# A change to a kernel

A Trainium2 kernel in raw Bass. Each change is traced through the code before it is run; then its result is given, and at the end why.

## The reference

~~~python
import numpy as np
import jax
import jax.numpy as jnp
def _softmax(x, axis=-1):
    return jax.nn.softmax(x, axis=axis)
def _gelu(x):
    return jax.nn.gelu(x, approximate=True)
def _silu(x):
    return jax.nn.silu(x)
def _sigmoid(x):
    return jax.nn.sigmoid(x)
def _layernorm(x, axis=-1, eps=1e-5):
    m = jnp.mean(x, axis=axis, keepdims=True)
    v = jnp.var(x, axis=axis, keepdims=True)
    return (x - m) / jnp.sqrt(v + eps)
def _scatter_add(tgt, idx, src, axis=0):
    return tgt.at[idx].add(src)
def _segment_sum(src, seg, n):
    return jax.ops.segment_sum(src, seg, n)
kernel_name = 'mk_adj_resnorm_d1_adj_512_8ec49c'
def setup_inputs(seed: int = 0):
    np.random.seed(seed)
    _w = jnp.asarray
    def _rec_inputs():
        import jax
        import jax.numpy as jnp
        _gk = jax.random.key(seed)
        x = -0.0002928 + 1 * jax.random.normal(jax.random.fold_in(_gk, 1), (8, 2048, 512), jnp.float32)
        _a = jax.random.bernoulli(jax.random.fold_in(_gk, 2), 0.00390625, (8, 2048, 2048))
        adj = _a.astype(jnp.int32)
        return x, adj
    x, adj = _rec_inputs()
    def _L0_gnn_setup():
        import jax, jax.numpy as jnp
        import numpy as np
        ALPHA = 0.2
        def _leaky(x):
            return jnp.where(x >= 0, x, ALPHA * x)
        key = jax.random.key(seed)
        k1, k2, k3, k4 = jax.random.split(key, 4)
        B, N, F_in, F_out = (4, 2048, 512, 512)
        h = jax.random.normal(k1, (B, N, F_in), dtype=jnp.float32)
        W = jax.random.normal(k2, (F_in, F_out), dtype=jnp.float32) * 0.05
        a = jax.random.normal(k3, (2 * F_out, 1), dtype=jnp.float32) * 0.05
        adj = jax.random.randint(k4, (B, N, N), 0, 2, dtype=jnp.int32)
        return {'h': h, 'W': W, 'a': a, 'adj': adj}
    _L0_gnn_all = _L0_gnn_setup()
    _L0_gnn_in = {k: v for k, v in _L0_gnn_all.items() if k in ('W', 'a', )}
    del _L0_gnn_all
    return {
        "x": x,
        "adj": adj,
        "L0_gnn_W": _L0_gnn_in["W"],
        "L0_gnn_a": _L0_gnn_in["a"],
    }
def reference(x, adj, L0_gnn_W, L0_gnn_a):
    import jax
    import jax.numpy as jnp
    def _L0_gnn_ref(h, W, a, adj):
        import jax, jax.numpy as jnp
        import numpy as np
        ALPHA = 0.2
        def _leaky(x):
            return jnp.where(x >= 0, x, ALPHA * x)
        F_out = W.shape[1]
        Wh = jnp.matmul(h, W)
        Wh_sg = jax.lax.stop_gradient(Wh)
        a1 = a[:F_out, 0]
        a2 = a[F_out:, 0]
        s_i = Wh_sg @ a1
        s_j = Wh_sg @ a2
        e = _leaky(s_i[:, :, None] + s_j[:, None, :])
        e = jnp.where(adj > 0, e, jnp.float32(-9000000000000000.0))
        attention = jax.nn.softmax(e, axis=1)
        h_prime = jnp.einsum('bij,bjf->bif', attention, Wh)
        return _leaky(h_prime)
    x = _layernorm(x + _L0_gnn_ref(x, L0_gnn_W, L0_gnn_a, adj), axis=-1)
    return x
_drawn_inputs = setup_inputs
def setup_inputs(seed=0):
    import zlib
    import numpy as np
    out = dict(_drawn_inputs(seed))
    spreads = {}
    factors = {}
    for name, (base, spread) in spreads.items():
        noise = np.random.default_rng([zlib.crc32(name.encode()), seed]).standard_normal(out[name].shape)
        drawn = base * np.exp(spread * noise) if base else spread * noise
        out[name] = jnp.asarray(drawn.astype(out[name].dtype))
    for name, factor in factors.items():
        out[name] = (out[name] * factor).astype(out[name].dtype)
    return out
~~~

## The kernel

This version passes the check below. Parts that the changes do not touch are left out, as marked.

~~~python
import concourse.bass as bass
from concourse import mybir
from contextlib import ExitStack
def graph_attention_resnorm(nc, x, adj, w, a, out):
    f32, f16, bf16, i32 = mybir.dt.float32, mybir.dt.float16, mybir.dt.bfloat16, mybir.dt.int32
    ALU, ACT, AX = mybir.AluOpType, mybir.ActivationFunctionType, mybir.AxisListType
    P = 128
    B, N, D = x.shape
    KT = D // P
    STEPS = N // P
    GT = 4
    GROUPS = STEPS // GT
    IT = STEPS // GT
    PAIR = 2
# ... lines 15 to 22 stand in the diff
    MASKED = -float(2 ** 53)
    SHIFT = 10.0
    TOP = float(2 ** 14)
    TINY = 1e-30
    CAST, TURN, RECT, SCORE, SPLIT = 8, 6, 6, 5, 4
    x_rows = x.rearrange("b (t p) d -> b t p d", p=P)
    out_rows = out.rearrange("b (t p) d -> b p t d", p=P)
    adj_rows = adj.rearrange("b (t p) j -> b p t j", p=P)
    w_rows = w.rearrange("(t p) f -> p t f", p=P)
    a_rows = a.rearrange("(s f) o -> s (f o)", s=2)
    ctx = ExitStack()
    with ctx:
        def sb(name, shape, dt=f32):
            return ctx.enter_context(nc.sbuf_tensor(name, shape, dt))
        def pb(name, shape, dt=f32):
            return ctx.enter_context(nc.psum_tensor(name, shape, dt))
        def sem(name):
            return ctx.enter_context(nc.semaphore(name))
        adj_sb = sb("adj_sb", [P, RING, CR, PAIR * P], i32)
        mask = sb("mask", [P, 2, STEPS, PAIR * P], bf16)
        score = sb("score", [P, 2, N])
        prob_hi = sb("prob_hi", [P, 2 * GT, N], f16)
        prob_lo = sb("prob_lo", [P, 2 * GT, N], f16)
        val_hi = sb("val_hi", [P, 2 * GT, D], f16)
# ... lines 47 to 55 stand in the diff
        w_lo = sb("w_lo", [P, KT, D], f16)
        wa = sb("wa", [P, 2, D])
        si = sb("si", [P, N])
        si_next = sb("si_next", [P, N])
        diag = sb("diag", [P, GT, P])
        ident = sb("ident", [P, P])
        ident_b = sb("ident_b", [P, P], bf16)
        ones = sb("ones", [P, P])
        junk_d = sb("junk_d", [P, 2, D], bf16)
        junk_a = sb("junk_a", [P, 2, D], bf16)
        s1 = sb("s1", [P, STEPS])
        s2_next = sb("s2_next", [P, STEPS])
# ... lines 68 to 74 stand in the diff
        negm = sb("negm", [P, 2])
# ... lines 76 to 86 stand in the diff
        turned = pb("turned", [P, N], bf16)
        proj = pb("proj", [P, D])
        aux = pb("aux", [P, D])
        main = [pb(f"main{k}", [P, D]) for k in range(IT)]
# ... lines 91 to 99 stand in the diff
        setup_act = sem("setup_act")
        setup_pe = sem("setup_pe")
        cast_done = sem("cast_done")
        turn_done = sem("turn_done")
        score_done = sem("score_done")
        rect_done = sem("rect_done")
        leaky_done = sem("leaky_done")
        negm_done = sem("negm_done")
        exp_done = sem("exp_done")
# ... lines 109 to 113 left out
        xlo_done = sem("xlo_done")
# ... lines 115 to 120 left out
        hrect_done = sem("hrect_done")
        hscaled_done = sem("hscaled_done")
        hleaky_done = sem("hleaky_done")
        resid_done = sem("resid_done")
        bn_part = sem("bn_part")
        bn_done = sem("bn_done")
        rstd_part = sem("rstd_part")
        rstd_done = sem("rstd_done")
        norm_done = sem("norm_done")
        sums_vec = sem("sums_vec")
        sums_act = sem("sums_act")
        diag_done = sem("diag_done")
        spread_done = sem("spread_done")
        spread_read = sem("spread_read")
        scale_part = sem("scale_part")
        scale_done = sem("scale_done")
        switched = sem("switched")
# ... lines 138 to 140 left out
        LEAD = {s.name: 1 for s in (hleaky_done, main_done, bn_done, hscaled_done, rstd_part, norm_done, resid_done)}
        LEAD.update({s.name: 16 for s in stored})
        def lead(eng, *sems):
            for s in sems:
                eng.sem_inc(s, LEAD[s.name])
        def wait(eng, s, b, per_batch, count):
            v = b * per_batch + count + (LEAD.get(s.name, 0) if per_batch else 0)
            if not isinstance(v, int) or v > 0:
                eng.wait_ge(s, v)
        def part(eng):
            eng.sem_inc(passed, 1)
# ... lines 152 to 182 stand in the diff
                        k = CS * pt + c
                        r, ck = pt // PAIR, CS * (pt % PAIR) + c
                        wait(sp, cast_done, pb_, CS * STEPS, k - RING + 1)
                        part(sp)
                        sp.dma_start(
                            adj_sb[:, k % RING, :, :],
                            adj_rows[pb_, :, CR * ck:CR * ck + CR, r * PAIR * P:(r + 1) * PAIR * P],
                        ).then_inc(adj_in[k % RING], 16)
                if real(b, l, TURN):
                    pb_, pt = place(b, l + TURN)
# ... lines 193 to 219 stand in the diff
            nc.gpsimd.memset(ident[:, :], 0.0).then_inc(const_made, 1)
            nc.gpsimd.memset(ones[:, :], 1.0).then_inc(const_made, 1)
            nc.gpsimd.memset(half[:, :], -0.5).then_inc(const_made, 1)
            pool.wait_ge(const_made, 3)
            nc.gpsimd.affine_select(out=ident[:, :], in_=ident[:, :], compare_op=ALU.not_equal, fill=1.0,
                                    base=0, pattern=[[-1, P]], channel_multiplier=1).then_inc(const_made, 1)
# ... lines 226 to 256 stand in the diff
            lead(act, hscaled_done)
            act.wait_ge(setup_vec, 7)
            nc.scalar.activation(w_scaled, w_sb, ACT.Copy, scale=wscale).then_inc(setup_act, 1)
            act.wait_ge(setup_act, 1)
            nc.scalar.activation(w_hi[:, :, :], w_scaled, ACT.Copy).then_inc(setup_act, 1)
            for s in range(2):
# ... lines 263 to 271 stand in the diff
                    last = nc.scalar.activation(diag[:, t, :], ident[:, :], ACT.Copy, scale=s1[:, GT * k + t:GT * k + t + 1])
                last.then_inc(diag_done, 1)
            def take_spread(b, k):
# ... lines 275 to 281 stand in the diff
                wait(act, plo_done, pb_, STEPS, pt - 1)
                wait(act, switched, pb_, 1, 1)
                nc.scalar.activation(score[:, pt % 2, :], si[:, :], ACT.Relu, bias=s2[:, pt:pt + 1],
                                     scale=RISE).then_inc(rect_done, 1)
            def exponential(b, l):
                pb_, pt = place(b, l + SCORE)
                q = pt % 2
                wait(act, score_done, pb_, STEPS, pt + 1)
                nc.scalar.activation(negm[:, q:q + 1], peak[:, q:q + 1], ACT.Copy, scale=-1.0, bias=SHIFT).then_inc(negm_done, 1)
                wait(act, negm_done, pb_, STEPS, pt + 1)
                wait(act, inv_done, pb_, STEPS, pt - 1)
                nc.scalar.activation(score[:, q, :], score[:, q, :], ACT.Exp, bias=negm[:, q:q + 1],
                                     accum_out=colsum[:, q:q + 1]).then_inc(exp_done, 1)
            def split_prob(b, l):
                pb_, pt = place(b, l + SPLIT)
                wait(act, exp_done, pb_, STEPS, pt + 1)
                wait(act, main_done, pb_, IT * STEPS, IT * GT * (pt // GT - 1))
                nc.scalar.activation(prob_hi[:, pt % (2 * GT), :], score[:, pt % 2, :], ACT.Copy).then_inc(phi_done, 1)
            def split_value(b, l):
                pb_, pt = place(b, l + SPLIT)
                wait(act, inv_done, pb_, STEPS, pt + 1)
                wait(act, proj_done, pb_, STEPS, pt + 1)
                nc.scalar.activation(val_hi[:, pt % (2 * GT), :], proj[:, :], ACT.Copy,
                                     scale=inv[:, pt % 2:pt % 2 + 1]).then_inc(vhi_done, 1)
            def split_x(b, l):
# ... lines 307 to 359 stand in the diff
                diagonals(0, k)
                take_spread(0, k)
            diagonal_of_max(0)
            run(act, step)
        @block.tensor
        def _(pe):
            def spread(n):
                return nc.tensor.matmul(aux[:, 0:n], ones[:, :], diag[:, 0:n // P, :], start=True, stop=True)
            lead(pe, main_done)
# ... lines 369 to 377 left out
            def spread_sums(b, k):
                wait(pe, diag_done, b, GROUPS + 1, k + 1)
                spread(P if k == GROUPS else GT * P).then_inc(spread_done, 1)
            def turn_mask(b, l):
                pb_, pt = place(b, l + TURN)
# ... lines 383 to 388 left out
            def turn_x(b, l):
                pb_, pt = place(b, l + SCORE)
                wait(pe, x_in[pt % 2], pb_, 16 * STEPS // 2, 16 * (pt // 2 + 1))
                wait(pe, xlo_done, pb_, STEPS, pt)
                for k in range(KT):
                    last = nc.tensor.transpose(aux[:, k * P:(k + 1) * P], x_sb[:, pt % 2, k * P:(k + 1) * P], ident[:, :])
                last.then_inc(xt_done, 1)
            def project(b, l):
                pb_, pt = place(b, l + SPLIT)
                wait(pe, xlo_done, pb_, STEPS, pt + 1)
                wait(pe, vlo_done, pb_, STEPS, pt)
                terms = [(xt_hi, w_hi), (xt_hi, w_lo), (xt_lo, w_hi)]
                for k in range(KT):
                    for n, (l_, r_) in enumerate(terms):
                        last = nc.tensor.matmul(proj[:, :], l_[:, pt % 2, k * P:(k + 1) * P], r_[:, k, :],
                                                start=(k == 0 and n == 0), stop=(k == KT - 1 and n == 2))
                last.then_inc(proj_done, 1)
# ... lines 406 to 412 stand in the diff
                    wait(pe, freed_act, b, STEPS, IT * l + k - IT + 1)
                else:
                    wait(pe, freed_vec, b, (GROUPS - 1) * STEPS, IT + IT * l + k - IT + 1 - STEPS)
                for j in range(GT):
                    if it == 0:
                        wait(pe, plo_done, b, STEPS, GT * g + j + 1)
                        wait(pe, vlo_done, b, STEPS, GT * g + j + 1)
                    ph = prob_hi[:, first + j, it * P:(it + 1) * P]
                    pl = prob_lo[:, first + j, it * P:(it + 1) * P]
                    nc.tensor.matmul(main[k][:, :], ph, val_hi[:, first + j, :], start=(j == 0), stop=False)
                    nc.tensor.matmul(main[k][:, :], ph, val_lo[:, first + j, :], start=False, stop=False)
# ... lines 424 to 452 stand in the diff
            run(pe, step)
        @block.vector
        def _(dve):
            dve.sem_inc(freed_vec, IT)
            lead(dve, bn_done, norm_done)
            dve.wait_ge(start_in, 32)
            nc.vector.tensor_reduce(wmax, w_sb, AX.XY, ALU.max, apply_absolute_value=True).then_inc(setup_vec, 1)
            dve.wait_ge(const_made, 5)
            dve.wait_ge(setup_vec, 1)
            nc.vector.tensor_scalar(diag[:, 0, :], ident[:, :], wmax, None, ALU.mult).then_inc(setup_vec, 1)
            dve.wait_ge(setup_pe, 1)
            nc.vector.reduce_max(wtop, aux[:, 0:P], AX.X).then_inc(setup_vec, 1)
            dve.wait_ge(setup_vec, 3)
            nc.vector.tensor_scalar(wtop, wtop, TINY, None, ALU.max).then_inc(setup_vec, 1)
            dve.wait_ge(setup_vec, 4)
            nc.vector.tensor_scalar(wunit, wtop, 1.0 / TOP ** 2, None, ALU.mult).then_inc(setup_vec, 1)
            nc.vector.reciprocal(winv, wtop).then_inc(setup_vec, 1)
            dve.wait_ge(setup_vec, 6)
            nc.vector.tensor_scalar(wscale, winv, TOP, None, ALU.mult).then_inc(setup_vec, 1)
            for s in range(2):
                for k in range(KT):
                    wait(dve, wa_part, 0, 0, s * KT + k - 1)
                    nc.vector.tensor_tensor_reduce(
                        out=junk_d[:, k % 2, :], in0=w_sb[:, k, :], in1=a_sb[:, s, :], scale=1.0, scalar=0.0,
                        op0=ALU.mult, op1=ALU.add, accum_out=wacol[:, s * KT + k:s * KT + k + 1]).then_inc(wa_part, 1)
            dve.wait_ge(wa_part, 2 * KT)
            for s in range(2):
                if s:
                    dve.wait_ge(setup_pe, 2)
                for k in range(KT):
                    last = nc.vector.tensor_scalar(diag[:, k, :], ident[:, :], wacol[:, s * KT + k:s * KT + k + 1],
                                                   None, ALU.mult)
                last.then_inc(setup_vec, 1)
            dve.wait_ge(setup_act, 2)
            nc.vector.tensor_tensor(w_lo[:, :, :], w_scaled, w_hi[:, :, :], ALU.subtract).then_inc(setup_vec, 1)
# ... lines 488 to 528 stand in the diff
                wait(dve, turn_done, pb_, STEPS, pt + 1)
                wait(dve, leaky_done, pb_, STEPS, pt + 1)
                part(dve)
                nc.vector.tensor_tensor_reduce(
                    out=score[:, q, :], in0=turned[:, :], in1=score[:, q, :], scale=ALPHA, scalar=-3.0e38,
                    op0=ALU.add, op1=ALU.max, accum_out=peak[:, q:q + 1]).then_inc(score_done, 1)
            def low_prob(b, l):
                pb_, pt = place(b, l + SPLIT)
                wait(dve, phi_done, pb_, STEPS, pt + 1)
# ... lines 538 to 544 stand in the diff
            def low_value(b, l):
                pb_, pt = place(b, l + SPLIT)
                wait(dve, vhi_done, pb_, STEPS, pt + 1)
                nc.vector.scalar_tensor_tensor(
                    out=val_lo[:, pt % (2 * GT), :], in0=proj[:, :], scalar=inv[:, pt % 2:pt % 2 + 1],
                    in1=val_hi[:, pt % (2 * GT), :], op0=ALU.mult, op1=ALU.subtract).then_inc(vlo_done, 1)
            def cast_mask(b, l, c):
                if real(b, l, CAST):
                    pb_, pt = place(b, l + CAST)
                    r, k, ck = pt // PAIR, CS * pt + c, CS * (pt % PAIR) + c
                    wait(dve, turn_done, pb_, STEPS, PAIR * (r - 1))
                    wait(dve, adj_in[k % RING], pb_, 16 * CS * STEPS // RING, 16 * (k // RING + 1))
                    nc.vector.tensor_scalar(mask[:, r % 2, CR * ck:CR * ck + CR, :], adj_sb[:, k % RING, :, :],
                                            0.0, MASKED, ALU.is_le, ALU.mult).then_inc(cast_done, 1)
            def low_x(b, l):
                pb_, pt = place(b, l + SCORE)
                wait(dve, xhi_done, pb_, STEPS, pt + 1)
                nc.vector.scalar_tensor_tensor(
                    out=xt_lo[:, pt % 2, :], in0=aux[:, :], scalar=xscale, in1=xt_hi[:, pt % 2, :],
                    op0=ALU.mult, op1=ALU.subtract).then_inc(xlo_done, 1)
            def add_rows(b, l, k):
                g, t = l // GT, l % GT
                it = IT * t + k
                wait(dve, main_done, b, IT * STEPS, IT * l + k + 1)
                if g == 1:
                    wait(dve, freed_act, b, STEPS, it + 1)
# ... lines 571 to 633 stand in the diff
            scales(0)
            run(dve, step)
_INS = ["x", "adj", "L0_gnn_W", "L0_gnn_a"]
def kernel(**inputs):
    import numpy as np
    import concourse.bacc as bacc
    from concourse.bass_utils import run_bass_kernel_spmd
    nc = bacc.Bacc("TRN2", target_bir_lowering=False, num_devices=1,
                   dynamic_dma_scratch_size=1024)
# ... lines 643 to 652 left out
~~~

## The check

Each version is built for the chip and then run in the instruction-level simulator with its race detector on. The run must end, and the outputs must be finite and agree with the reference within bounds. A version can fail by a data race, a semaphore race, a deadlock, NaN or inf, wrong values, a read of memory that it has not written, or a refusal by the build. The simulator fills memory that was never written with NaN and refuses most reads of bytes that still belong to an earlier tile.

## Change 1, to the kernel above

~~~diff
--- before.py
+++ after.py
@@ -15,8 +15,12 @@
     CHUNKS = 4
     CR = STEPS // CHUNKS
     CS = CHUNKS // PAIR
-    XS = 2
     RING = 4
+    SUMS = {4: (0, 1, 2), 5: (3, 4, 5), 6: (6, 7, 8), 7: (9, 10, 11), 8: (12, 13), 9: (14, 15)}
+    SPREADS = {5: 0, 6: 1, 7: 2, 9: 3, 10: 4}
+    ENDS = [(0, 1), (2, 3, 4), (5, 6, 7), (8, 9, 10), (11, 12, 13), (14, 15)]
+    END0 = STEPS - GT
+    FIRST, LAST = 4, STEPS + 4
     ALPHA = 0.2
     EPS = 1e-5
     RISE = 1 / ALPHA - 1
@@ -47,9 +51,8 @@
         val_lo = sb("val_lo", [P, 2 * GT, D], f16)
         acc = sb("acc", [P, STEPS, D])
         x_sb = sb("x_sb", [P, 2, D])
-        xstat = sb("xstat", [P, 2, D])
-        xres = sb("xres", [P, 2, D])
-        hrect = sb("hrect", [P, 2, D])
+        x_ring = sb("x_ring", [P, RING, D])
+        hrect = sb("hrect", [P, RING, D])
         xt_hi = sb("xt_hi", [P, 2, KT * P], f16)
         xt_lo = sb("xt_lo", [P, 2, KT * P], f16)
         w_hi = sb("w_hi", [P, KT, D], f16)
@@ -68,7 +71,7 @@
         s2 = sb("s2", [P, STEPS])
         l1 = sb("l1", [P, STEPS])
         small = sb("small", [P, 16])
-        l1max, xmax, xinv, xscale_next, unscale_next = (small[:, c:c + 1] for c in range(5))
+        l1max, xmax, xinv = (small[:, c:c + 1] for c in range(3))
         xscale, unscale_cur, unscale_neg, unscale_pos = (small[:, c:c + 1] for c in range(5, 9))
         wmax, wtop, winv, wscale, wunit = (small[:, c:c + 1] for c in range(9, 14))
         peak = sb("peak", [P, 2])
@@ -76,11 +79,12 @@
         colsum = sb("colsum", [P, 2])
         inv = sb("inv", [P, 2])
         wacol = sb("wacol", [P, 2 * KT])
-        bn = sb("bn", [P, IT, 6])
-        mv = sb("mv", [P, IT, 2])
-        vareps = sb("vareps", [P, IT])
-        rstd = sb("rstd", [P, IT])
-        half = sb("half", [P, IT])
+        EM = max(len(e) for e in ENDS)
+        bn = sb("bn", [P, EM, 6])
+        mv = sb("mv", [P, EM, 2])
+        vareps = sb("vareps", [P, EM])
+        rstd = sb("rstd", [P, EM])
+        half = sb("half", [P, EM])
         w_sb = acc[:, 0:KT, :]
         w_scaled = acc[:, KT:2 * KT, :]
         a_sb = acc[:, 2 * KT:2 * KT + 2, :]
@@ -91,9 +95,9 @@
         start_in = sem("start_in")
         adj_in = [sem(f"adj_in{k}") for k in range(RING)]
         x_in = [sem(f"x_in{k}") for k in range(2)]
-        xstat_in = [sem(f"xstat_in{k}") for k in range(2)]
-        xres_in = [sem(f"xres_in{k}") for k in range(2)]
-        stored = [sem(f"stored{k}") for k in range(GT)]
+        xstat_in = [sem(f"xstat_in{k}") for k in range(RING)]
+        xres_in = [sem(f"xres_in{k}") for k in range(RING)]
+        stored = [sem(f"stored{k}") for k in range(len(ENDS))]
         const_made = sem("const_made")
         setup_vec = sem("setup_vec")
         wa_part = sem("wa_part")
@@ -152,31 +156,48 @@
         def real(b, l, ahead):
             return not isinstance(b, int) or 0 <= STEPS * b + l + ahead < STEPS * B
         def run(eng, step):
-            for l in range(STEPS - CAST - 1, STEPS):
+            for l in range(STEPS - CAST - 1, LAST):
                 step(-1, l)
             with eng.Fori(0, B - 1) as b:
-                for l in range(STEPS):
+                for l in range(FIRST, LAST):
                     step(b, l)
-            for l in range(STEPS):
+            for l in range(FIRST, LAST):
                 step(B - 1, l)
         def place(b, l):
             return b + l // STEPS, l % STEPS
+        def follows(b):
+            return not isinstance(b, int) or 0 <= b < B - 1
+        def ends(b, l, after):
+            e = l - END0 - after
+            return e if 0 <= e < len(ENDS) and not (isinstance(b, int) and b < 0) else None
         @block.sync
         def _(sp):
             lead(sp, *stored)
             sp.dma_start(w_sb, w_rows).then_inc(start_in, 16)
             sp.dma_start(a_sb, a_rows.rearrange("s (o f) -> o s f", o=1).to_broadcast([P, 2, D])).then_inc(start_in, 16)
             def load_stat(b, t):
-                wait(sp, sums_vec, b, 2 * STEPS, 2 * (t - 1))
-                part(sp)
-                wait(sp, sums_act, b, STEPS, t - 1)
-                part(sp)
-                sp.dma_start(xstat[:, t % 2, :], x_rows[b, t, :, :]).then_inc(xstat_in[t % 2], 16)
+                if t < RING:
+                    if not isinstance(b, int) or b > 0:
+                        wait(sp, resid_done, b - 1, STEPS, 0)
+                        part(sp)
+                else:
+                    wait(sp, sums_vec, b, 2 * STEPS, 2 * (t - RING + 1))
+                    part(sp)
+                    wait(sp, sums_act, b, STEPS, t - RING + 1)
+                    part(sp)
+                sp.dma_start(x_ring[:, t % RING, :], x_rows[b, t, :, :]).then_inc(xstat_in[t % RING], 16)
+            def load_resid(b, t):
+                if t < RING:
+                    if follows(b):
+                        wait(sp, sums_vec, b + 1, 2 * STEPS, 2 * (STEPS - RING + t + 1))
+                        part(sp)
+                        wait(sp, sums_act, b + 1, STEPS, STEPS - RING + t + 1)
+                        part(sp)
+                else:
+                    wait(sp, resid_done, b, STEPS, t - RING + 1)
+                    part(sp)
+                sp.dma_start(x_ring[:, t % RING, :], x_rows[b, t, :, :]).then_inc(xres_in[t % RING], 16)
             def step(b, l):
-                if b != B - 1 if isinstance(b, int) else True:
-                    if not isinstance(b, int) and l < STEPS // XS or (isinstance(b, int) and b >= 0 and l < STEPS // XS):
-                        for t in range(XS * l, XS * l + XS):
-                            load_stat(b + 1, t)
                 if real(b, l, CAST + 1):
                     pb_, pt = place(b, l + CAST + 1)
                     for c in range(CS):
@@ -193,27 +214,26 @@
                     wait(sp, xt_done, pb_, STEPS, pt - 1)
                     part(sp)
                     sp.dma_start(x_sb[:, pt % 2, :], x_rows[pb_, pt, :, :]).then_inc(x_in[pt % 2], 16)
-                if isinstance(b, int) and b < 0:
-                    return
-                if l >= STEPS - GT:
-                    t = l - (STEPS - GT)
-                    for it in range(IT * t, IT * t + IT):
-                        wait(sp, resid_done, b, STEPS, max(it - 1, 0))
-                        part(sp)
-                        sp.dma_start(xres[:, it % 2, :], x_rows[b, it, :, :]).then_inc(xres_in[it % 2], 16)
-                    if t:
-                        store(b, t - 1)
-                    if t == GT - 1:
-                        store(b, t)
-            def store(b, t):
-                wait(sp, norm_done, b, STEPS, IT * t + IT)
+                if follows(b):
+                    for t in SUMS.get(l + 1, ()) + (SUMS[FIRST] if l == FIRST else ()):
+                        load_stat(b + 1, t)
+                e = ends(b, l, 0)
+                if e is not None:
+                    for t in ENDS[e]:
+                        load_resid(b, t)
+                e = ends(b, l, 2)
+                if e is not None:
+                    store(b, e)
+            def store(b, e):
+                t, n = ENDS[e][0], len(ENDS[e])
+                wait(sp, norm_done, b, STEPS, t + n)
                 part(sp)
-                sp.dma_start(out_rows[b, :, IT * t:IT * t + IT, :], acc[:, IT * t:IT * t + IT, :]).then_inc(stored[t], 16)
+                sp.dma_start(out_rows[b, :, t:t + n, :], acc[:, t:t + n, :]).then_inc(stored[e], 16)
             for t in range(STEPS):
                 load_stat(0, t)
             run(sp, step)
-            for t in range(GT):
-                sp.wait_ge(stored[t], 16 * B + LEAD[stored[t].name])
+            for e in range(len(ENDS)):
+                sp.wait_ge(stored[e], 16 * B + LEAD[stored[e].name])
         @block.gpsimd
         def _(pool):
             lead(pool, hleaky_done, rstd_part, resid_done)
@@ -226,31 +246,26 @@
             pool.wait_ge(const_made, 4)
             nc.gpsimd.tensor_copy(ident_b[:, :], ident[:, :]).then_inc(const_made, 1)
             def step(b, l):
+                e = ends(b, l, 1)
+                if e is not None:
+                    for t in ENDS[e]:
+                        wait(pool, hscaled_done, b, STEPS, t + 1)
+                        nc.gpsimd.tensor_tensor(acc[:, t, :], acc[:, t, :], hrect[:, t % RING, :], ALU.add).then_inc(hleaky_done, 1)
+                        wait(pool, hleaky_done, b, STEPS, t + 1)
+                        wait(pool, xres_in[t % RING], b, 16 * STEPS // RING, 16 * (t // RING + 1))
+                        nc.gpsimd.tensor_tensor(acc[:, t, :], acc[:, t, :], x_ring[:, t % RING, :], ALU.add).then_inc(resid_done, 1)
                 if real(b, l, RECT):
                     pb_, pt = place(b, l + RECT)
                     wait(pool, rect_done, pb_, STEPS, pt + 1)
                     nc.gpsimd.tensor_tensor(score[:, pt % 2, :], score[:, pt % 2, :], si[:, :], ALU.add).then_inc(leaky_done, 1)
-                if isinstance(b, int) and b < 0:
-                    return
-                if l >= STEPS - GT:
-                    t = l - (STEPS - GT)
-                    if t:
-                        deviations(b, t - 1)
-                    for it in range(IT * t, IT * t + IT):
-                        wait(pool, hscaled_done, b, STEPS, it + 1)
-                        nc.gpsimd.tensor_tensor(acc[:, it, :], acc[:, it, :], hrect[:, it % 2, :], ALU.add).then_inc(hleaky_done, 1)
-                        wait(pool, hleaky_done, b, STEPS, it + 1)
-                        wait(pool, xres_in[it % 2], b, 16 * STEPS // 2, 16 * (it // 2 + 1))
-                        nc.gpsimd.tensor_tensor(acc[:, it, :], acc[:, it, :], xres[:, it % 2, :], ALU.add).then_inc(resid_done, 1)
-                    if t == GT - 1:
-                        deviations(b, t)
-            def deviations(b, t):
-                wait(pool, bn_done, b, GT, t + 1)
-                part(pool)
-                nc.gpsimd.tensor_scalar(vareps[:, :], mv[:, :, 1], EPS, None, ALU.add).then_inc(rstd_part, 1)
-                wait(pool, rstd_part, b, GT, t + 1)
-                wait(pool, norm_done, b, STEPS, IT * t)
-                nc.gpsimd.tensor_tensor(rstd[:, :], vareps[:, :], half[:, :], ALU.pow).then_inc(rstd_done, 1)
+                if e is not None:
+                    n = len(ENDS[e])
+                    wait(pool, bn_done, b, len(ENDS), e + 1)
+                    part(pool)
+                    nc.gpsimd.tensor_scalar(vareps[:, 0:n], mv[:, 0:n, 1], EPS, None, ALU.add).then_inc(rstd_part, 1)
+                    wait(pool, rstd_part, b, len(ENDS), e + 1)
+                    wait(pool, norm_done, b, STEPS, ENDS[e][0])
+                    nc.gpsimd.tensor_tensor(rstd[:, 0:n], vareps[:, 0:n], half[:, 0:n], ALU.pow).then_inc(rstd_done, 1)
             run(pool, step)
         @block.scalar
         def _(act):
@@ -263,9 +278,9 @@
                 act.wait_ge(setup_pe, 2 + s)
                 nc.scalar.activation(wa[:, s, :], aux[:, :], ACT.Copy).then_inc(setup_act, 1)
             def sum_tile(b, t):
-                wait(act, xstat_in[t % 2], b, 16 * STEPS // 2, 16 * (t // 2 + 1))
+                wait(act, xstat_in[t % RING], b, 16 * STEPS // RING, 16 * (t // RING + 1))
                 wait(act, sums_act, b, STEPS, t - 1)
-                nc.scalar.activation(junk_a[:, t % 2, :], xstat[:, t % 2, :], ACT.Abs, accum_out=l1[:, t:t + 1]).then_inc(sums_act, 1)
+                nc.scalar.activation(junk_a[:, t % 2, :], x_ring[:, t % RING, :], ACT.Abs, accum_out=l1[:, t:t + 1]).then_inc(sums_act, 1)
             def diagonals(b, k):
                 wait(act, sums_vec, b, 2 * STEPS, 2 * (GT * k + GT))
                 for t in range(GT):
@@ -275,7 +290,7 @@
                 wait(act, spread_done, b, GROUPS + 1, k + 1)
                 nc.scalar.activation(si_next[:, GT * P * k:GT * P * (k + 1)], aux[:, :], ACT.Copy).then_inc(spread_read, 1)
             def diagonal_of_max(b):
-                wait(act, scale_part, b, 4, 1)
+                wait(act, scale_part, b, 3, 1)
                 nc.scalar.activation(diag[:, 0, :], ident[:, :], ACT.Copy, scale=l1max).then_inc(diag_done, 1)
             def rectify(b, l):
                 pb_, pt = place(b, l + RECT)
@@ -307,53 +322,55 @@
                 pb_, pt = place(b, l + SCORE)
                 wait(act, xt_done, pb_, STEPS, pt + 1)
                 wait(act, proj_done, pb_, STEPS, pt - 1)
+                if pt == 0:
+                    wait(act, scale_done, pb_, 1, 1)
                 nc.scalar.activation(xt_hi[:, pt % 2, :], aux[:, :], ACT.Copy, scale=xscale).then_inc(xhi_done, 1)
             def keep_first(b, it):
                 wait(act, main_done, b, IT * STEPS, it + 1)
-                wait(act, stored[it // IT], b, 16, 0)
+                wait(act, stored[next(e for e, ts in enumerate(ENDS) if it in ts)], b, 16, 0)
                 nc.scalar.activation(acc[:, it, :], main[it % IT][:, :], ACT.Copy).then_inc(freed_act, 1)
             def scale_rows(b, it):
                 wait(act, freed_vec, b, (GROUPS - 1) * STEPS, IT + (GROUPS - 2) * STEPS + it + 1)
-                wait(act, hleaky_done, b, STEPS, max(it - 1, 0))
-                if it == 0:
+                if it < RING:
+                    wait(act, hleaky_done, b, STEPS, 0)
                     wait(act, unscale_done, b, 1, 1)
-                nc.scalar.activation(hrect[:, it % 2, :], acc[:, it, :], ACT.Relu, scale=unscale_pos).then_inc(hrect_done, 1)
+                else:
+                    wait(act, hleaky_done, b, STEPS, it - RING + 1)
+                nc.scalar.activation(hrect[:, it % RING, :], acc[:, it, :], ACT.Relu, scale=unscale_pos).then_inc(hrect_done, 1)
                 wait(act, hrect_done, b, STEPS, it + 1)
                 nc.scalar.activation(acc[:, it, :], acc[:, it, :], ACT.Copy, scale=unscale_neg).then_inc(hscaled_done, 1)
             def step(b, l):
-                before = isinstance(b, int) and b < 0
-                follows = not isinstance(b, int) or 0 <= b < B - 1
-                g, t = l // GT, l % GT
-                def rows(k):
-                    if before:
-                        return
-                    if g == 0:
-                        keep_first(b, IT * t + k)
-                    if g == GROUPS - 1:
-                        scale_rows(b, IT * t + k)
+                def rows(l, k):
+                    mb, ml = place(b, l)
+                    if real(b, l, 0) and ml < GT:
+                        keep_first(mb, IT * ml + k)
                 if real(b, l, SPLIT):
                     split_prob(b, l)
-                rows(0)
+                rows(l - 1, IT - 1)
+                if follows(b) and l - 1 in SPREADS and SPREADS[l - 1] < GROUPS:
+                    take_spread(b + 1, SPREADS[l - 1])
+                if real(b, l, SCORE):
+                    exponential(b, l)
                 if real(b, l, SPLIT):
                     split_value(b, l)
-                if real(b, l, SCORE):
-                    exponential(b, l)
-                rows(1)
-                if follows and l < STEPS // XS:
-                    for q in range(XS * l, XS * l + XS):
-                        sum_tile(b + 1, q)
-                if follows and l % 2 == 0 and 2 <= l <= 2 * GROUPS:
-                    take_spread(b + 1, l // 2 - 1)
+                if real(b, l, RECT):
+                    rectify(b, l)
+                rows(l, 0)
                 if real(b, l, SCORE):
                     split_x(b, l)
-                if real(b, l, RECT):
-                    rectify(b, l)
-                rows(2)
-                if follows and l % 2 == 1 and l < 2 * GROUPS:
-                    diagonals(b + 1, l // 2)
-                if follows and l == 2 * GROUPS:
-                    diagonal_of_max(b + 1)
-                rows(3)
+                if follows(b):
+                    for t in SUMS.get(l, ()):
+                        sum_tile(b + 1, t)
+                    if SPREADS.get(l, GROUPS) < GROUPS:
+                        diagonals(b + 1, SPREADS[l])
+                    if SPREADS.get(l) == GROUPS:
+                        diagonal_of_max(b + 1)
+                rows(l, 1)
+                e = ends(b, l, 0)
+                if e is not None:
+                    for t in ENDS[e]:
+                        scale_rows(b, t)
+                rows(l, 2)
             for t in range(STEPS):
                 sum_tile(0, t)
             for k in range(GROUPS):
@@ -406,7 +423,7 @@
             def rows(b, l, k):
                 g, t = l // GT, l % GT
                 it = IT * t + k
-                first = 2 * GT * 0 + GT * (g % 2)
+                first = GT * (g % 2)
                 if g == 0 and t == 0:
                     wait(pe, freed_vec, b, (GROUPS - 1) * STEPS, k + 1)
                 elif g == 0 or (g == 1 and t == 0):
@@ -424,29 +441,25 @@
                     last = nc.tensor.matmul(main[k][:, :], pl, val_hi[:, first + j, :], start=False, stop=(j == GT - 1))
                 last.then_inc(main_done, 1)
             def step(b, l):
-                before = isinstance(b, int) and b < 0
-                follows = not isinstance(b, int) or 0 <= b < B - 1
+                makes = real(b, l, 0)
+                mb, ml = place(b, l)
                 if real(b, l, SPLIT):
                     project(b, l)
-                if follows and l % 2 == 0 and 2 <= l <= 2 * GROUPS:
-                    spread_sums(b + 1, l // 2 - 1)
-                if not before:
-                    rows(b, l, 0)
-                if follows and l == 2 * GROUPS + 1:
-                    spread_sums(b + 1, GROUPS)
+                if real(b, l, SCORE):
+                    if follows(b) and l - 1 in SPREADS:
+                        wait(pe, spread_read, b + 1, GROUPS + 1, SPREADS[l - 1] + 1)
+                    turn_x(b, l)
+                if makes:
+                    rows(mb, ml, 0)
                 if real(b, l, TURN):
                     turn_mask(b, l)
-                if not before:
-                    rows(b, l, 1)
-                if follows and l % 2 == 0 and 2 <= l <= 2 * GROUPS:
-                    wait(pe, spread_read, b + 1, GROUPS + 1, l // 2)
-                if follows and l == 2 * GROUPS + 1:
-                    wait(pe, spread_read, b + 1, GROUPS + 1, GROUPS + 1)
-                if real(b, l, SCORE):
-                    turn_x(b, l)
-                if not before:
-                    rows(b, l, 2)
-                    rows(b, l, 3)
+                for k in range(1, IT):
+                    if makes:
+                        rows(mb, ml, k)
+                if follows(b) and l in SPREADS:
+                    pb_, pt = place(b, l + SCORE)
+                    wait(pe, xlo_done, pb_, STEPS, pt + 1)
+                    spread_sums(b + 1, SPREADS[l])
             for k in range(GROUPS + 1):
                 spread_sums(0, k)
                 wait(pe, spread_read, 0, GROUPS + 1, k + 1)
@@ -488,41 +501,37 @@
             dve.wait_ge(setup_vec, 10)
             dve.wait_ge(setup_act, 4)
             def sum_tile(b, t):
-                wait(dve, xstat_in[t % 2], b, 16 * STEPS // 2, 16 * (t // 2 + 1))
+                wait(dve, xstat_in[t % RING], b, 16 * STEPS // RING, 16 * (t // RING + 1))
                 for side, sums in enumerate((s1, s2_next)):
                     wait(dve, sums_vec, b, 2 * STEPS, 2 * t + side - 1 if t else 0)
                     nc.vector.tensor_tensor_reduce(
-                        out=junk_d[:, side, :], in0=xstat[:, t % 2, :], in1=wa[:, side, :], scale=1.0, scalar=0.0,
+                        out=junk_d[:, side, :], in0=x_ring[:, t % RING, :], in1=wa[:, side, :], scale=1.0, scalar=0.0,
                         op0=ALU.mult, op1=ALU.add, accum_out=sums[:, t:t + 1]).then_inc(sums_vec, 1)
             def largest_sum(b):
                 wait(dve, sums_act, b, STEPS, STEPS)
                 nc.vector.reduce_max(l1max, l1[:, :], AX.X).then_inc(scale_part, 1)
-            def scales(b):
-                wait(dve, spread_done, b, GROUPS + 1, GROUPS + 1)
-                nc.vector.reduce_max(xmax, aux[:, 0:P], AX.X).then_inc(spread_read, 1)
-                wait(dve, spread_read, b, GROUPS + 1, GROUPS + 1)
-                nc.vector.tensor_scalar(xmax, xmax, TINY, None, ALU.max).then_inc(scale_part, 1)
-                wait(dve, scale_part, b, 4, 2)
-                nc.vector.reciprocal(xinv, xmax).then_inc(scale_part, 1)
-                nc.vector.tensor_scalar(unscale_next, xmax, wunit, None, ALU.mult).then_inc(scale_part, 1)
-                wait(dve, scale_part, b, 4, 4)
-                nc.vector.tensor_scalar(xscale_next, xinv, TOP, None, ALU.mult).then_inc(scale_done, 1)
             def take_unscale(b):
                 wait(dve, hscaled_done, b, STEPS, 0)
                 nc.vector.tensor_scalar(unscale_neg, unscale_cur, ALPHA, None, ALU.mult)
                 nc.vector.tensor_scalar(unscale_pos, unscale_cur, 1 - ALPHA, None, ALU.mult).then_inc(unscale_done, 1)
-            def switch(b):
-                wait(dve, leaky_done, b, STEPS, 0)
+            def scales(b):
+                wait(dve, spread_done, b, GROUPS + 1, GROUPS + 1)
                 wait(dve, xhi_done, b, STEPS, 0)
                 wait(dve, xlo_done, b, STEPS, 0)
                 wait(dve, unscale_done, b, 1, 0)
-                wait(dve, scale_done, b, 1, 1)
+                nc.vector.reduce_max(xmax, aux[:, 0:P], AX.X).then_inc(spread_read, 1)
                 wait(dve, spread_read, b, GROUPS + 1, GROUPS + 1)
+                nc.vector.tensor_scalar(xmax, xmax, TINY, None, ALU.max).then_inc(scale_part, 1)
+                wait(dve, scale_part, b, 3, 2)
+                nc.vector.reciprocal(xinv, xmax).then_inc(scale_part, 1)
+                nc.vector.tensor_scalar(unscale_cur, xmax, wunit, None, ALU.mult)
+                wait(dve, scale_part, b, 3, 3)
+                nc.vector.tensor_scalar(xscale, xinv, TOP, None, ALU.mult).then_inc(scale_done, 1)
+            def switch(b):
+                wait(dve, leaky_done, b, STEPS, 0)
+                wait(dve, spread_read, b, GROUPS + 1, GROUPS)
                 nc.vector.tensor_copy(si[:, :], si_next[:, :])
-                nc.vector.tensor_scalar(s2[:, :], s2_next[:, :], RISE, None, ALU.mult)
-                nc.vector.tensor_copy(unscale_cur, unscale_next)
-                nc.vector.tensor_copy(xscale, xscale_next).then_inc(switched, 1)
-                wait(dve, switched, b, 1, 1)
+                nc.vector.tensor_scalar(s2[:, :], s2_next[:, :], RISE, None, ALU.mult).then_inc(switched, 1)
             def mask_score(b, l):
                 pb_, pt = place(b, l + SCORE)
                 q = pt % 2
@@ -538,7 +547,7 @@
                 nc.vector.tensor_tensor(prob_lo[:, pt % (2 * GT), :], score[:, pt % 2, :], prob_hi[:, pt % (2 * GT), :],
                                         ALU.subtract).then_inc(plo_done, 1)
             def invert(b, l):
-                pb_, pt = place(b, l + SPLIT)
+                pb_, pt = place(b, l + SCORE)
                 wait(dve, exp_done, pb_, STEPS, pt + 1)
                 wait(dve, vlo_done, pb_, STEPS, pt - 1)
                 nc.vector.reciprocal(inv[:, pt % 2:pt % 2 + 1], colsum[:, pt % 2:pt % 2 + 1]).then_inc(inv_done, 1)
@@ -571,63 +580,59 @@
                 else:
                     wait(dve, freed_vec, b, (GROUPS - 1) * STEPS, IT + (g - 2) * STEPS + it + 1)
                 nc.vector.tensor_tensor(acc[:, it, :], main[k][:, :], acc[:, it, :], ALU.add).then_inc(freed_vec, 1)
-            def moments(b, t):
-                for k in range(IT):
-                    wait(dve, resid_done, b, STEPS, IT * t + k + 1)
-                    wait(dve, bn_done, b, GT, t)
-                    nc.vector.bn_stats(bn[:, k, :], acc[:, IT * t + k, :]).then_inc(bn_part, 1)
-                wait(dve, bn_part, b, STEPS, IT * t + IT)
-                wait(dve, rstd_part, b, GT, t)
+            def moments(b, e):
+                for k, t in enumerate(ENDS[e]):
+                    wait(dve, resid_done, b, STEPS, t + 1)
+                    wait(dve, bn_done, b, len(ENDS), e)
+                    nc.vector.bn_stats(bn[:, k, :], acc[:, t, :]).then_inc(bn_part, 1)
+                wait(dve, bn_part, b, STEPS, ENDS[e][-1] + 1)
+                wait(dve, rstd_part, b, len(ENDS), e)
+                wait(dve, norm_done, b, STEPS, ENDS[e][0])
                 part(dve)
-                for k in range(IT):
+                for k in range(len(ENDS[e])):
                     last = nc.vector.bn_aggr(mv[:, k, :], bn[:, k, :])
                 last.then_inc(bn_done, 1)
-            def normalise(b, t):
-                wait(dve, rstd_done, b, GT, t + 1)
-                for k in range(IT):
-                    it = IT * t + k
-                    nc.vector.tensor_scalar(acc[:, it, :], acc[:, it, :], mv[:, k, 0:1], rstd[:, k:k + 1],
+            def normalise(b, e):
+                wait(dve, rstd_done, b, len(ENDS), e + 1)
+                for k, t in enumerate(ENDS[e]):
+                    nc.vector.tensor_scalar(acc[:, t, :], acc[:, t, :], mv[:, k, 0:1], rstd[:, k:k + 1],
                                             ALU.subtract, ALU.mult).then_inc(norm_done, 1)
             def step(b, l):
-                before = isinstance(b, int) and b < 0
-                follows = not isinstance(b, int) or 0 <= b < B - 1
-                g, t = l // GT, l % GT
-                def rows(k):
-                    if not before and g > 0:
-                        add_rows(b, l, k)
+                def rows(l, k):
+                    mb, ml = place(b, l)
+                    if real(b, l, 0) and ml >= GT:
+                        add_rows(mb, ml, k)
                 if real(b, l, SCORE):
                     mask_score(b, l)
-                rows(0)
+                rows(l - 1, IT - 1)
+                e = ends(b, l, 2)
+                if e is not None:
+                    normalise(b, e)
+                if l == STEPS - RECT and real(b, l, RECT):
+                    switch(b + 1)
+                if l == STEPS - SCORE and not (isinstance(b, int) and b < 0):
+                    take_unscale(b)
+                if l == STEPS - SCORE and follows(b):
+                    scales(b + 1)
                 if real(b, l, SPLIT):
-                    invert(b, l)
                     low_prob(b, l)
                     low_value(b, l)
+                rows(l, 0)
                 cast_mask(b, l, 0)
-                rows(1)
-                if follows and l < STEPS // XS:
-                    for q in range(XS * l, XS * l + XS):
-                        sum_tile(b + 1, q)
-                    if l == STEPS // XS - 1:
-                        largest_sum(b + 1)
-                if follows and l == 2 * GROUPS + 1:
-                    scales(b + 1)
                 if real(b, l, SCORE):
                     low_x(b, l)
-                if l == STEPS - RECT and not before:
-                    take_unscale(b)
-                if l == STEPS - RECT and real(b, l, RECT):
-                    switch(b + 1)
-                rows(2)
-                last_group = not before and g == GROUPS - 1
-                if last_group and t:
-                    moments(b, t - 1)
-                rows(3)
+                    invert(b, l)
+                rows(l, 1)
+                if follows(b):
+                    for t in SUMS.get(l, ()):
+                        sum_tile(b + 1, t)
+                    if l == max(SUMS):
+                        largest_sum(b + 1)
                 cast_mask(b, l, 1)
-                if last_group and t:
-                    normalise(b, t - 1)
-                if last_group and t == GT - 1:
-                    moments(b, t)
-                    normalise(b, t)
+                rows(l, 2)
+                e = ends(b, l, 1)
+                if e is not None:
+                    moments(b, e)
             for t in range(STEPS):
                 sum_tile(0, t)
             largest_sum(0)
~~~

### Trace

1. Hunks in order.
 - Constants: `XS` goes; `SUMS`, `SPREADS`, `ENDS`, `END0`=12, `FIRST`=4, `LAST`=20 arrive.
 - `x_ring` [P,4,D] replaces `xstat` and `xres`; `hrect` grows to 4 slots.
 - `small` loses `xscale_next` and `unscale_next`. `bn`, `mv`, `vareps`, `rstd`, `half` go from 4 to EM=3.
 - `xstat_in` and `xres_in` get 4 semaphores each, `stored` gets 6.
 - `run` shifts the body to l=4..19.
 - SP: new ring loads, new stores. Pool: end work before the score add, deviations in the same step.
 - ACT, PE, DVE: reordered steps; `scales` writes `xscale` and `unscale_cur` directly; `switch` keeps only si and s2; `invert` moves to SCORE.

2. Space. x_ring is 8 KiB against 8 KiB removed; hrect adds 4 KiB. The part sizes in bytes per partition: adj_sb 4·4·256·4=16384; mask 2·16·256·2=16384; score 16384; prob_hi and prob_lo 32768 each; val_hi and val_lo 8192 each; acc 32768; x_sb 4096; x_ring 8192; hrect 8192; xt_hi and xt_lo 2048 each; w_hi and w_lo 4096 each; wa 4096; si and si_next 16384; diag 2048; ident 512, ident_b 256, ones 512; junk_d and junk_a 4096. Small ones are about 700. The sum is 16384·3+65536+16384+32768+4096+16384+4096+8192+4096+16384+2048+1280+4096+700, about 225,200 bytes. The Trainium skill's SBUF page gives 224 KiB = 229,376 active. The builder here reserves `dynamic_dma_scratch_size=1024`, leaving 228,352 before any other reserve. Roughly 3 KiB is free, so bytes are exact next.

3. Exact sum: 49152; +65536=114688; +16384=131072; +32768=163840; +4096=167936; +8192+8192=184320; +4096=188416; +8192=196608; +4096=200704; +16384=217088; +2048=219136; +1280=220416; +junk 4096=224512. Small: s1, s2_next, s2, l1 = 256; small 64; peak, negm, colsum, inv 32; wacol 32; bn 72, mv 24, three of 12. Total about 225,030. It fits below 228,352 with 3.3 KiB over, unless alignment or another reserve takes more; none is printed.

4. Loop shift. Prologue runs l=7..19 with b=-1; `real(-1,l,CAST)` at l=8 gives 0, and `SPLIT` at l=12 gives pt 0. At l=16..19 `real(-1,l,0)` gives batch 0, ml=0..3: rows, keep_first. Loop b covers l=4..19, then the last batch with `real` cutting l≥16. Coverage is contiguous: (b,19) is followed by (b+1,4). The Fori form uses b+1 for l≥16, and `place` gives that. On the loop's b=B-2, l=19, everything that goes through `place` belongs to B-1, which is real.

5. Who loads x_ring first? SP: `load_stat(0,t)` for 16 tiles; t<4 at b=0 no wait, t≥4 waits on sums of t-4. `xstat_in[t%4]` reaches 16·(t//4+1), four per batch =64: matches `16 * STEPS // RING`. Next batch: t<4 waits `resid_done` b-1 count 0, value b·16−16+LEAD... for b+1 in the loop that is `wait(resid_done, b, STEPS, 0)` = 16b+1. Does that cover residual reads of batch b−1 (all 16)? resid_done lead 1 plus 16b = batches 0..b−1. Good. For b=0 it is 1, met by lead; but then SUMS of batch 1 overwrites sums-loaded slots of batch 0: their readers are DVE and ACT sums of batch 0's last tiles 12..15. Does SP wait for those?

6. SP at (0,l=4) issues `load_stat(1,0)` waiting only resid_done ≥ 1. SP earlier issued `load_stat(0,15)` after `sums_vec ≥ 2·12`, so tiles 12..15 may be unread by that wait alone. In between SP in the prologue waits `xt_done` for x tiles and `cast_done`, e.g. l=19 `TURN` loads pt for batch 0 tile 9, waiting xt_done ≥ 8. `turn_x` on PE comes after PE's startup `spread_read` waits, which need diagonals, which need all sums_vec, and GROUPS+1 needs `scale_part` from `largest_sum`, which waits sums_act. So tile readers finish through a chain of semaphores before SP. Similarly in the loop, residual tiles 12..15 load after resid_done of t−3, and the next stat load waits all 16 resid of b−1: at (b,4), earlier. Closed.

7. `load_resid(b,t)` t<4 waits for sums of batch b+1, tiles 12..15: `2*(16-4+t+1)`. SUMS order ends at l=9; ends start at l=12. In the last batch `follows` is false: no wait. Slots then hold what? Batch B−1's stat tiles were read during b=B−2; and residuals of batch B−2 tiles 12..15 may still be being added. In (B−2), load_resid(15) at l=17. Ends at l=12..17 for batch b, resid at l=18. (B−1) l=12 load_resid(0): slot 0, previous user residual tile 12 of B−2. SP at store(B−2,5), l=19, waits `norm_done` for all 16, which follows resid. Closed. And stat loads for b+1 at l=4 follow too.

8. Stat lookahead: at l=4 SP loads SUMS[5] and SUMS[4]: `SUMS.get(l+1) + SUMS[FIRST]` = (3,4,5)+(0,1,2). The order is t=3,4,5,0,1,2. `load_stat(b+1,4)` waits `sums_vec` for 2·(4−4+1)=2 of batch b+1, i.e. tile 0 summed. Tile 0's load is issued by SP after it, in program order. Who sums tile 0? DVE `sum_tile(b+1,0)` waits `xstat_in[0]` ≥ 64(b+1)+16. That load sits behind SP's wait.

9. Does any other increment let it through? `xstat_in[0]` after batch 0 is 64 and the wait is 80; only t=0,4,8,12 loads add, and t=0 of batch 1 comes after the blocked wait. `sums_vec` needs 32·1+2=34 and stands at 32. Is the tuple order really so? `SUMS.get(5, ()) + (SUMS[FIRST] if l == FIRST else ())`: precedence gives get(5)=(3,4,5) first, then (0,1,2). `part(sp)` increments `passed` only. `wait` builds v = b·per_batch+count with lead 0 for sums_vec. In the Fori, b=0: v=(0+1)·32+2=34. A cycle: SP waits on DVE, DVE waits on SP.

10. Could LEAD or setup over-increment sums_vec? LEAD names only hleaky, main, bn, hscaled, rstd_part, norm, resid and stored. Sum_tile increments twice per tile, 32 in start. The batch 0 startup covers exactly 16 tiles. The block stands at the first loop trip, l=4. B=8 so the loop runs.

11. Remaining: `scales` at l=11 reads aux after `spread_done`, and `scale_part` counts 3 per batch (largest, max, reciprocal) with 3 waits: fits. `split_x` at pt 0 waits scale_done. PE spreads wait xlo_done before aux is overwritten, and `turn_x` waits spread_read. ENDS sizes 2,3,3,3,3,2 sum to 16. These hold.

12. Forecast: SP stalls at `load_stat(1,4)` for a sum of tile 0 whose load it has not yet issued. The cycle depends on no timing and is met in the first trip of the loop, so a hang comes before any end-of-batch fault.

Verdict before the run: it deadlocks (chance of passing: 4 in 100).

### Result

The version deadlocked.

~~~text
DeadlockException: Deadlock detected!
simulate(): machine quiescent with 38 timeline(s) still parked — deadlock:
  core 0 I-1077: parked on SemWait { wait: SyncWait { sync_type: semaphore, id: 129, ant_name: Some("rect_done"), wait_mode: sem_ge_reg, wait_value: None, wait_reg: Some("Pool_tmp_1074") }, receive_overhead_ns: 35 }
  core 0 I-284: parked on SemWait { wait: SyncWait { sync_type: semaphore, id: 154, ant_name: Some("sums_vec"), wait_mode: sem_ge_reg, wait_value: None, wait_reg: Some("SP_tmp_281") }, receive_overhead_ns: 0 }
  core 0 I-3342: parked on SemWait { wait: SyncWait { sync_type: semaphore, id: 128, ant_name: Some("score_done"), wait_mode: sem_ge_reg, wait_value: None, wait_reg: Some("PE_tmp_3339") }, receive_overhead_ns: 29 }
~~~

## Trying a fix

Steps 8 and 9 found it. SP's I-284 parked on `sums_vec` is that wait; `rect_done` and `score_done` are likely its consequences, and only three of 38 timelines are printed. The repair must issue tiles 0 to 2 before 3 to 5, keeping the ring waits.

~~~diff
--- before.py
+++ after.py
@@ -216,5 +216,5 @@
                     sp.dma_start(x_sb[:, pt % 2, :], x_rows[pb_, pt, :, :]).then_inc(x_in[pt % 2], 16)
                 if follows(b):
-                    for t in SUMS.get(l + 1, ()) + (SUMS[FIRST] if l == FIRST else ()):
+                    for t in (SUMS[FIRST] if l == FIRST else ()) + SUMS.get(l + 1, ()):
                         load_stat(b + 1, t)
                 e = ends(b, l, 0)
~~~

Tiles 0 to 3 now load before SP waits for the sum of tile 0, so both summing engines can supply it; tile 5 then needs only tile 1. Later lists are already ascending. Slots, counts and space stay unchanged. The risk is a fault the early stop hid: the residual ring, `scales` on `aux`, or stores against `keep_first`. Recounting their steps finds the producers in the same or an earlier step, so a pass is likely. Chance of passing: 86 in 100.

The patched version passed the check.

The run bears out the forecast: the deadlock is gone and no later fault shows. The patched version was not run on a chip. The patch cures the fault with no added wait, and it gives up neither the prefetch one step ahead nor the shared ring. The printed lines show no second place to mend, since `SUMS` is ascending within and across its later keys. The hunks of change 1 passed only together, so none is proven alone.

## Why change 1 failed

The rule comes from the code: a wait may not precede, on its own queue, the only DMA that leads to its increment. Before the change, `range(XS * l, XS * l + XS)` issued the loads in ascending order, so each awaited tile's load stood ahead of the wait. A chip would hang too (not run): the Trainium skill's hang page lists unsatisfiable semaphore waits as a cause.

The trace in hindsight. The trace's forecast was right, and steps 8 and 9 decided it. Two figures are slightly off. Step 2 takes the small tensors as about 700 bytes, and the terms that step 3 lists add up to 516. The byte sum in step 3 recounts to 225,028, which leaves 3,324 bytes below 228,352, so 3.2 KiB and not 3.3.

The result settles the space doubt of steps 2 and 3, since this version was built and simulated. The pass of the patched version, which differs only in the load order, means the simulator found no fault in the ring reuse of steps 5 to 7 or the scale handover of step 11. The trace named no second fault.

To carry over. When loads into a ring are prefetched in batches and each later load waits for the reader of an earlier tile, write out the issue order of every batch and check that every awaited tile's load, where it is issued on the queue that waits, precedes the wait.
